# A change to a kernel

A Trainium2 kernel in raw Bass. Each change is traced through the code before it is run; then its result is given, and at the end why.

## The inputs

From the reference program:

~~~python
kernel_name = 'mk_dlrm_tower_d1_rec_r8_18a944'
~~~

The reference program's inputs, by name, type and shape:

~~~text
dense_ctx: float32 [512, 16]
ids: int32 [512, 32]
tbl_0: float32 [1250, 64]
tbl_1: float32 [12500, 64]
tbl_2: float32 [1250, 64]
tbl_3: float32 [1250, 64]
tbl_4: float32 [1000, 64]
tbl_5: float32 [1250, 64]
tbl_6: float32 [12500, 64]
tbl_7: float32 [1000, 64]
tbl_8: float32 [1000, 64]
tbl_9: float32 [12500, 64]
tbl_10: float32 [12500, 64]
tbl_11: float32 [125000, 64]
tbl_12: float32 [125000, 64]
tbl_13: float32 [125000, 64]
tbl_14: float32 [12500, 64]
tbl_15: float32 [1250, 64]
tbl_16: float32 [1000, 64]
tbl_17: float32 [1250, 64]
tbl_18: float32 [1250, 64]
tbl_19: float32 [1250, 64]
tbl_20: float32 [12500, 64]
tbl_21: float32 [12500, 64]
tbl_22: float32 [1250, 64]
tbl_23: float32 [1250, 64]
tbl_24: float32 [1250, 64]
tbl_25: float32 [1000, 64]
tbl_26: float32 [1250, 64]
tbl_27: float32 [1250, 64]
tbl_28: float32 [1250, 64]
tbl_29: float32 [1000, 64]
tbl_30: float32 [1250, 64]
tbl_31: float32 [1000, 64]
W_top1: float32 [512, 512]
b_top1: float32 [512]
W_top2: float32 [512, 256]
b_top2: float32 [256]
W_top3: float32 [256, 1]
L0_rec_kernel: float32 [64, 496, 64]
~~~

## The kernel

This version passes the check below.

~~~python
from contextlib import ExitStack
import numpy as np
import concourse.bass as bass
from concourse import mybir
from concourse.alu_op_type import AluOpType as ALU
F32, F32R, I32 = mybir.dt.float32, mybir.dt.float32r, mybir.dt.int32
ACT = mybir.ActivationFunctionType
P = 128
BATCH, FIELDS, EMBED = 512, 32, 64
DENSE, HID1, HID2 = 16, 512, 256
NB = BATCH // P
GROUPS = FIELDS // 2
PSUM_BANKS, BANK = 8, 512
BLOCKS = [(j, pair) for j in range(1, FIELDS) for pair in range((j + 1) // 2)]
NBLOCKS = len(BLOCKS)
UNIT = 2
UNITS = [(j, pair, min(UNIT, (j + 1) // 2 - pair)) for j in range(1, FIELDS)
         for pair in range(0, (j + 1) // 2, UNIT)]
NUNITS = len(UNITS)
FIRST_BLOCK = [sum(u[2] for u in UNITS[:k]) for k in range(NUNITS + 1)]
UNITS_THROUGH = [sum(u[0] <= j for u in UNITS) for j in range(FIELDS)]
CHUNK = 64
CHUNKS = NBLOCKS // CHUNK
STRIPS = 4
SEL_W = 62
K_GROUP = 16
K_GROUPS = NBLOCKS // K_GROUP
K_STAGES = 3
K_RING = 8
ROW_RING = 16
M_RING = 3
T_RING = 3
COPY_RING = 2
P_RING = 7
LAG = 3
LO_LAG = 1
EARLY = 5
def unit_of_block(t):
    return next(k for k in range(NUNITS) if FIRST_BLOCK[k + 1] > t)
OPERANDS_AFTER, LO_AFTER = {-1: [0, 1]}, {-1: [0, 1]}
for _f in range(2, FIELDS):
    _last = UNITS_THROUGH[_f - 1] - 1
    _first = UNITS_THROUGH[_f - 2]
    OPERANDS_AFTER.setdefault(_last if _f <= EARLY else _first, []).append(_f)
    LO_AFTER.setdefault(_last if _f <= EARLY else min(_first + LO_LAG, _last), []).append(_f)
SPLIT_AFTER = {-1: [0, 1]}
for _g in range(2, K_GROUPS):
    _at = UNITS_THROUGH[_g - 1] - 1 if _g < K_RING else unit_of_block(K_GROUP * (_g - K_RING + 1) + 8)
    SPLIT_AFTER.setdefault(_at, []).append(_g)
GATHERED = 22
def on_pool(k):
    return UNITS[k][0] >= GATHERED and k % 4 == 3
def pool_units(k):
    return sum(on_pool(i) for i in range(k + 1))
def dve_units(k):
    return k + 1 - pool_units(k)
def tower(nc, ids, tables, kernel_t, consts, w1, dense_t, b1, w2, b2, w3, y):
    ctx = ExitStack()
    with ctx:
        def sb(name, shape, dt=F32):
            return ctx.enter_context(nc.sbuf_tensor(name, shape, dt))
        def ps(name, shape):
            return ctx.enter_context(nc.psum_tensor(name, shape, F32))
        def sem(name):
            return ctx.enter_context(nc.semaphore(name))
        idx = sb("idx", [P, FIELDS * NB], I32)
        rows = sb("rows", [P, ROW_RING, NB, EMBED])
        const = sb("const", [P, P + SEL_W])
        identity, selector = const[:, 0:P], const[:, P:P + SEL_W]
        rows_twice = sb("rows_twice", [P, 2, NB, 2, EMBED])
        e_pair = sb("e_pair", [P, GROUPS, BATCH])
        e_hi = sb("e_hi", [P, M_RING, BATCH], F32R)
        e_lo = sb("e_lo", [P, M_RING, BATCH], F32R)
        k_stage = sb("k_stage", [P, K_STAGES, K_GROUP // 2, P])
        k_split = sb("k_split", [P, K_RING * K_GROUP // 2, 2, P], F32R)
        t_copy = sb("t_copy", [P, COPY_RING, UNIT * BATCH])
        prod = sb("prod", [P, P_RING, UNIT * BATCH])
        z_sb = sb("z_sb", [P, CHUNKS, BATCH])
        dense_sb = sb("dense_sb", [P, BATCH])
        w1_sb = sb("w1_sb", [P, CHUNKS + 1, HID1])
        w2_sb = sb("w2_sb", [P, HID1 // P, HID2])
        w3_sb = sb("w3_sb", [P, HID2 // P])
        b1_sb = sb("b1_sb", [P, HID1 // P])
        b2_sb = sb("b2_sb", [P, HID2 // P])
        h1_sb = rows[:, 0:8].rearrange("p (m f) t e -> p m (f t e)", m=4)
        h2_sb = rows[:, 8:12].rearrange("p (m f) t e -> p m (f t e)", m=2)
        y_sb = rows[0:1, 12:14].rearrange("p f t e -> p (f t e)")
        t_ps = ps("t_ps", [P, T_RING * UNIT, BANK])
        tr_ps = ps("tr_ps", [P, NB, P])
        z_ps = ps("z_ps", [P, BANK])
        ids_arrived = sem("ids_arrived")
        const_arrived = sem("const_arrived")
        weights_arrived = sem("weights_arrived")
        rows_arrived = [sem(f"rows_arrived_{f}") for f in range(FIELDS)]
        k_arrived = [sem(f"k_arrived_{s}") for s in range(K_STAGES)]
        k_hi_done = sem("k_hi_done")
        k_lo_done = sem("k_lo_done")
        doubled = sem("doubled")
        transposed = sem("transposed")
        e_hi_done = sem("e_hi_done")
        e_pair_done = sem("e_pair_done")
        e_lo_done = sem("e_lo_done")
        t_done = sem("t_done")
        t_copied = sem("t_copied")
        prod_done = sem("prod_done")
        pool_prod_done = sem("pool_prod_done")
        summed = sem("summed")
        z_done = sem("z_done")
        h1_ready, h1_act = sem("h1_ready"), sem("h1_act")
        h2_ready, h2_act = sem("h2_ready"), sem("h2_act")
        y_ready, y_done, y_stored = sem("y_ready"), sem("y_done"), sem("y_stored")
        block = ctx.enter_context(nc.Block())
        def halves(g):
            ring = (g % K_RING) * (K_GROUP // 2)
            at = slice(ring, ring + K_GROUP // 2)
            return g % K_STAGES, at, ((slice(0, 64), slice(64, 128), 0), (slice(64, 128), slice(0, 64), 1))
        def wait_for_sum(engine, k):
            if k >= P_RING:
                engine.wait_ge(summed, -(-FIRST_BLOCK[k - P_RING + 1] // STRIPS))
        def freed_units(g):
            return unit_of_block(K_GROUP * (g - K_RING + 1) - 1) + 1
        @block.sync
        def _(sp):
            sp.dma_start(idx[:], ids).then_inc(ids_arrived, 16)
            sp.dma_start(const[:], consts).then_inc(const_arrived, 16)
            for g in range(K_GROUPS):
                if g >= K_STAGES:
                    sp.wait_ge(k_lo_done, 2 * (g - K_STAGES + 1))
                n = K_GROUP // 2
                sp.dma_start(k_stage[:, g % K_STAGES], kernel_t[:, g * n:(g + 1) * n, :]).then_inc(
                    k_arrived[g % K_STAGES], 16)
                if g == K_STAGES:
                    for dst, src in ((w1_sb, w1), (w2_sb, w2), (w3_sb, w3), (b1_sb, b1), (b2_sb, b2),
                                     (dense_sb, dense_t)):
                        sp.dma_start(dst[:], src).then_inc(weights_arrived, 16)
            sp.wait_ge(y_done, 1)
            sp.dma_start(y, y_sb).then_inc(y_stored, 16)
            sp.wait_ge(y_stored, 16)
        @block.gpsimd
        def _(pool):
            pool.wait_ge(ids_arrived, 16)
            for f in range(FIELDS):
                if f >= ROW_RING:
                    pool.wait_ge(doubled, f - ROW_RING + 1)
                for t in range(NB):
                    at = f * NB + t
                    nc.gpsimd.indirect_dma_start(
                        out=rows[:, f % ROW_RING, t, :], out_offset=None, in_=tables[f],
                        in_offset=bass.IndirectOffsetOnAxis(ap=idx[:, at:at + 1], axis=0),
                    ).then_inc(rows_arrived[f], 16)
            for f in range(FIELDS):
                pool.wait_ge(rows_arrived[f], 16 * NB)
            for k in range(NUNITS):
                if on_pool(k):
                    j, pair, n = UNITS[k]
                    pool.wait_ge(t_copied, pool_units(k))
                    wait_for_sum(pool, k)
                    nc.gpsimd.tensor_tensor(
                        prod[:, k % P_RING, 0:n * BATCH], t_copy[:, pool_units(k) % COPY_RING, 0:n * BATCH],
                        e_pair[:, pair:pair + n, :].rearrange("p n b -> p (n b)"), ALU.mult).then_inc(
                            pool_prod_done, 1)
        @block.scalar
        def _(act):
            def double(f):
                act.wait_ge(rows_arrived[f], 16 * NB)
                if f >= 2:
                    act.wait_ge(transposed, f - 1)
                nc.scalar.copy(rows_twice[:, f % 2],
                               rows[:, f % ROW_RING].unsqueeze(2).broadcast_to([P, NB, 2, EMBED])).then_inc(doubled, 1)
            def operands(f):
                act.wait_ge(transposed, f + 1)
                half = slice(64 * (f % 2), 64 * (f % 2) + 64)
                nc.scalar.copy(e_pair[half, f // 2, :], tr_ps[half].rearrange("p t b -> p (t b)")).then_inc(
                    e_pair_done, 1)
                if f >= 1:
                    if f > M_RING:
                        act.wait_ge(t_done, UNITS_THROUGH[f - M_RING])
                    nc.scalar.copy(e_hi[:, f % M_RING, :], tr_ps[:].rearrange("p t b -> p (t b)")).then_inc(
                        e_hi_done, 1)
            def split(g):
                stage, at, parts = halves(g)
                act.wait_ge(k_arrived[stage], 16 * (g // K_STAGES + 1))
                if g >= K_RING:
                    act.wait_ge(t_done, freed_units(g))
                for here, _, col in parts:
                    nc.scalar.copy(k_split[here, at, col, :], k_stage[here, stage]).then_inc(k_hi_done, 1)
            double(0)
            double(1)
            for k in range(-1, NUNITS):
                if k >= 0 and on_pool(k):
                    n = UNITS[k][2]
                    bank = UNIT * (k % T_RING)
                    act.wait_ge(t_done, k + 1)
                    if pool_units(k) > COPY_RING:
                        act.wait_ge(pool_prod_done, pool_units(k) - COPY_RING)
                    nc.scalar.copy(t_copy[:, pool_units(k) % COPY_RING, 0:n * BATCH],
                                   t_ps[:, bank:bank + n, :].rearrange("p n b -> p (n b)")).then_inc(t_copied, 1)
                for f in OPERANDS_AFTER.get(k, ()):
                    operands(f)
                for g in SPLIT_AFTER.get(k, ()):
                    split(g)
                for f in OPERANDS_AFTER.get(k, ()):
                    if 0 < f < FIELDS - 1:
                        double(f + 1)
                done = FIRST_BLOCK[max(k - LAG, 0)] // CHUNK
                before = FIRST_BLOCK[max(k - 1 - LAG, 0)] // CHUNK
                for c in range(before, done):
                    act.wait_ge(summed, (c + 1) * CHUNK // STRIPS)
                    nc.scalar.copy(z_sb[:, c, :], z_ps[:]).then_inc(z_done, 1)
            act.wait_ge(summed, NBLOCKS // STRIPS)
            nc.scalar.copy(z_sb[:, CHUNKS - 1, :], z_ps[:]).then_inc(z_done, 1)
            act.wait_ge(weights_arrived, 16 * 6)
            for m in range(0, HID1 // P, 2):
                act.wait_ge(h1_ready, m + 1)
                nc.scalar.activation(h1_sb[:, m, :], t_ps[:, m, :], ACT.Relu, bias=b1_sb[:, m:m + 1]).then_inc(
                    h1_act, 1)
            act.wait_ge(h2_ready, 1)
            nc.scalar.activation(h2_sb[:, 0, :], t_ps[:, 4, :], ACT.Relu, bias=b2_sb[:, 0:1]).then_inc(h2_act, 1)
            act.wait_ge(y_ready, 1)
            nc.scalar.copy(y_sb, z_ps[0:1, :]).then_inc(y_done, 1)
        @block.vector
        def _(dve):
            def operands(f):
                if f >= 1:
                    dve.wait_ge(e_hi_done, f)
                    nc.vector.tensor_tensor(
                        e_lo[:, f % M_RING, :], tr_ps[:].rearrange("p t b -> p (t b)"),
                        e_hi[:, f % M_RING, :].bitcast(F32), ALU.subtract).then_inc(e_lo_done, 1)
            def split(g):
                stage, at, parts = halves(g)
                for n, (here, there, col) in enumerate(parts):
                    dve.wait_ge(k_hi_done, 2 * g + n + 1)
                    nc.vector.tensor_tensor(k_split[there, at, col, :], k_stage[here, stage],
                                            k_split[here, at, col, :].bitcast(F32),
                                            ALU.subtract).then_inc(k_lo_done, 1)
            for k in range(-1, NUNITS):
                if k >= 0 and not on_pool(k):
                    j, pair, n = UNITS[k]
                    if pair + n == (j + 1) // 2 or pair == 0:
                        dve.wait_ge(e_pair_done, min(2 * (pair + n), j + 1))
                    wait_for_sum(dve, k)
                    dve.wait_ge(t_done, k + 1)
                    bank = UNIT * (k % T_RING)
                    nc.vector.tensor_tensor(
                        prod[:, k % P_RING, 0:n * BATCH], t_ps[:, bank:bank + n, :].rearrange("p n b -> p (n b)"),
                        e_pair[:, pair:pair + n, :].rearrange("p n b -> p (n b)"), ALU.mult).then_inc(prod_done, 1)
                for f in LO_AFTER.get(k, ()):
                    operands(f)
                for g in SPLIT_AFTER.get(k, ()):
                    split(g)
            dve.wait_ge(weights_arrived, 16 * 6)
            for m in range(1, HID1 // P, 2):
                dve.wait_ge(h1_ready, m + 1)
                nc.vector.tensor_scalar(h1_sb[:, m, :], t_ps[:, m, :], b1_sb[:, m:m + 1], 0.0, ALU.add,
                                        ALU.max).then_inc(h1_act, 1)
            dve.wait_ge(h2_ready, 2)
            nc.vector.tensor_scalar(h2_sb[:, 1, :], t_ps[:, 5, :], b2_sb[:, 1:2], 0.0, ALU.add,
                                    ALU.max).then_inc(h2_act, 1)
        @block.tensor
        def _(pe):
            def transpose(f):
                if f >= 1:
                    pe.wait_ge(e_pair_done, f)
                if f >= 2:
                    pe.wait_ge(e_lo_done, f - 1)
                pe.wait_ge(doubled, f + 1)
                for t in range(NB):
                    last = nc.tensor.transpose(tr_ps[:, t, :], rows_twice[:, f % 2, t].rearrange("p h e -> p (h e)"),
                                               identity)
                last.then_inc(transposed, 1)
            def sum_up(first):
                chunk, within = divmod(first, CHUNK)
                if chunk and not within:
                    pe.wait_ge(z_done, chunk)
                last_unit = unit_of_block(first + STRIPS - 1)
                pe.wait_ge(prod_done, dve_units(last_unit))
                if pool_units(last_unit):
                    pe.wait_ge(pool_prod_done, pool_units(last_unit))
                r = within // STRIPS
                for s in range(STRIPS):
                    k = unit_of_block(first + s)
                    col = (first + s - FIRST_BLOCK[k]) * BATCH
                    last = nc.tensor.matmul(
                        z_ps[32 * s:32 * s + 32, :], selector[:, SEL_W - 32 - 2 * r:SEL_W - 2 * r],
                        prod[:, k % P_RING, col:col + BATCH], start=(within == 0),
                        stop=(within == CHUNK - STRIPS))
                last.then_inc(summed, 1)
            pe.wait_ge(const_arrived, 16)
            sums = 0
            for k in range(-1, NUNITS):
                if k >= 0:
                    j, pair, n = UNITS[k]
                    if pair == 0:
                        pe.wait_ge(e_lo_done, j)
                    if k >= T_RING:
                        if on_pool(k - T_RING):
                            pe.wait_ge(t_copied, pool_units(k - T_RING))
                        else:
                            pe.wait_ge(prod_done, dve_units(k - T_RING))
                    for i in range(n):
                        t = FIRST_BLOCK[k] + i
                        if t % K_GROUP == 0:
                            pe.wait_ge(k_lo_done, 2 * (t // K_GROUP + 1))
                        tile = k_split[:, t // 2 % (K_RING * K_GROUP // 2), t % 2, :]
                        bank = t_ps[:, UNIT * (k % T_RING) + i, :]
                        nc.tensor.matmul(bank, tile, e_hi[:, j % M_RING, :], start=True, stop=False)
                        last = nc.tensor.matmul(bank, tile, e_lo[:, j % M_RING, :], start=False, stop=True)
                    last.then_inc(t_done, 1)
                for f in OPERANDS_AFTER.get(k, ()):
                    transpose(f)
                while sums + STRIPS <= FIRST_BLOCK[max(k - LAG + 1, 0)]:
                    sum_up(sums)
                    sums += STRIPS
            while sums < NBLOCKS:
                sum_up(sums)
                sums += STRIPS
            pe.wait_ge(weights_arrived, 16 * 6)
            pe.wait_ge(z_done, CHUNKS)
            for m in range(HID1 // P):
                cols = slice(m * P, (m + 1) * P)
                nc.tensor.matmul(t_ps[:, m, :], w1_sb[:, CHUNKS, cols], dense_sb[:], start=True, stop=False)
                for c in range(CHUNKS):
                    last = nc.tensor.matmul(t_ps[:, m, :], w1_sb[:, c, cols], z_sb[:, c, :], start=False,
                                            stop=(c == CHUNKS - 1))
                last.then_inc(h1_ready, 1)
            pe.wait_ge(h1_act, HID1 // P)
            for m in range(HID2 // P):
                for c in range(HID1 // P):
                    last = nc.tensor.matmul(t_ps[:, 4 + m, :], w2_sb[:, c, m * P:(m + 1) * P], h1_sb[:, c, :],
                                            start=(c == 0), stop=(c == HID1 // P - 1))
                last.then_inc(h2_ready, 1)
            pe.wait_ge(h2_act, HID2 // P)
            for c in range(HID2 // P):
                last = nc.tensor.matmul(z_ps[0:1, :], w3_sb[:, c:c + 1], h2_sb[:, c, :], start=(c == 0),
                                        stop=(c == HID2 // P - 1))
            last.then_inc(y_ready, 1)
def kernel(**inputs):
    import concourse.bacc as bacc
    from concourse.bass_utils import run_bass_kernel_spmd
    pair_index = {}
    for i in range(FIELDS):
        for j in range(i + 1, FIELDS):
            pair_index[i, j] = len(pair_index)
    ids = np.asarray(inputs["ids"]).reshape(NB, P, FIELDS).transpose(1, 2, 0).reshape(P, FIELDS * NB)
    k_in = np.asarray(inputs["L0_rec_kernel"])
    w1_in = np.asarray(inputs["W_top1"])
    k_t = np.zeros((P, NBLOCKS // 2, 2, EMBED), k_in.dtype)
    w1 = np.zeros((CHUNKS + 1, P, HID1), w1_in.dtype)
    for t, (j, pair) in enumerate(BLOCKS):
        for h in range(2):
            i = 2 * pair + h
            if i < j:
                n = pair_index[i, j]
                k_t[64 * (t % 2):64 * (t % 2) + 64, t // 2, h, :] = k_in[:, n, :]
                within = t % CHUNK
                w1[t // CHUNK, 32 * (within % STRIPS) + 2 * (within // STRIPS) + h] = w1_in[n]
    w1[CHUNKS, 0:DENSE] = w1_in[len(pair_index):]
    dense_in = np.asarray(inputs["dense_ctx"])
    dense_t = np.zeros((P, BATCH), dense_in.dtype)
    dense_t[0:DENSE] = dense_in.T
    consts = np.zeros((P, P + SEL_W), np.float32)
    consts[:, 0:P] = np.eye(P)
    consts[0:64, P + 30] = 1.0
    consts[64:128, P + 31] = 1.0
    arrays = {
        "ids": ids,
        **{f"table_{f}": np.asarray(inputs[f"tbl_{f}"]) for f in range(FIELDS)},
        "kernel_t": k_t.reshape(P, NBLOCKS // 2, 2 * EMBED),
        "consts": consts,
        "w1": w1.transpose(1, 0, 2),
        "dense_t": dense_t,
        "b1": np.asarray(inputs["b_top1"]).reshape(HID1 // P, P).T,
        "w2": np.asarray(inputs["W_top2"]).reshape(HID1 // P, P, HID2).transpose(1, 0, 2),
        "b2": np.asarray(inputs["b_top2"]).reshape(HID2 // P, P).T,
        "w3": np.asarray(inputs["W_top3"]).reshape(HID2 // P, P).T,
    }
    arrays = {n: np.ascontiguousarray(a) for n, a in arrays.items()}
    nc = bacc.Bacc("TRN2", target_bir_lowering=False, num_devices=1)
    ap = {n: nc.dram_tensor(n, a.shape, mybir.dt.from_np(a.dtype), kind="ExternalInput").ap()
          for n, a in arrays.items()}
    y = nc.dram_tensor("y", (1, BATCH), F32, kind="ExternalOutput").ap()
    tower(nc, ap["ids"], [ap[f"table_{f}"] for f in range(FIELDS)], ap["kernel_t"], ap["consts"], ap["w1"],
          ap["dense_t"], ap["b1"], ap["w2"], ap["b2"], ap["w3"], y)
    result = run_bass_kernel_spmd(nc, [arrays], core_ids=[0])
    return np.asarray(result.results[0]["y"]).reshape(BATCH, 1)
~~~

## The check

Each version is built for the chip and then run in the instruction-level simulator with its race detector on. The run must end, and the outputs must be finite and agree with the reference within bounds. A version can fail by a data race, a semaphore race, a deadlock, NaN or inf, wrong values, a read of memory that it has not written, or a refusal by the build. The simulator fills memory that was never written with NaN and refuses most reads of bytes that still belong to an earlier tile.

## Change 1, to the kernel above

~~~diff
--- before.py
+++ after.py
@@ -28,21 +28,22 @@
 K_STAGES = 3
 K_RING = 8
 ROW_RING = 16
-M_RING = 3
+M_RING = 4
 T_RING = 3
 COPY_RING = 2
 P_RING = 7
 LAG = 3
 LO_LAG = 1
+LEAD = 3
 EARLY = 5
 def unit_of_block(t):
     return next(k for k in range(NUNITS) if FIRST_BLOCK[k + 1] > t)
 OPERANDS_AFTER, LO_AFTER = {-1: [0, 1]}, {-1: [0, 1]}
 for _f in range(2, FIELDS):
     _last = UNITS_THROUGH[_f - 1] - 1
-    _first = UNITS_THROUGH[_f - 2]
-    OPERANDS_AFTER.setdefault(_last if _f <= EARLY else _first, []).append(_f)
-    LO_AFTER.setdefault(_last if _f <= EARLY else min(_first + LO_LAG, _last), []).append(_f)
+    _at = _last if _f <= EARLY else max(_last - LEAD, UNITS_THROUGH[EARLY - 1])
+    OPERANDS_AFTER.setdefault(_at, []).append(_f)
+    LO_AFTER.setdefault(min(_at + LO_LAG, _last), []).append(_f)
 SPLIT_AFTER = {-1: [0, 1]}
 for _g in range(2, K_GROUPS):
     _at = UNITS_THROUGH[_g - 1] - 1 if _g < K_RING else unit_of_block(K_GROUP * (_g - K_RING + 1) + 8)
~~~

### Trace

1. The diff, hunk by hunk.
- `M_RING = 4`: `e_hi` and `e_lo` gain one slot each. The slot index `f % M_RING` and the wait `act.wait_ge(t_done, UNITS_THROUGH[f - M_RING])` shift.
- `LEAD = 3`: a new constant, read only in the schedule loop.
- `_at` replaces `_first`: the keys of `OPERANDS_AFTER` and `LO_AFTER` move. This touches `tr_ps`, `rows_twice`, and semaphores `doubled`, `transposed`, `e_pair_done`, `e_hi_done`, `e_lo_done`.

2. Space for `M_RING`, in bytes per partition. idx 512, rows 16384, const 760, rows_twice 4096, e_pair 32768, e_hi 8192, e_lo 8192, k_stage 12288, k_split 65536, t_copy 8192, prod 28672, z_sb 8192 (256 blocks, 4 chunks), dense 2048, w1 10240, w2 4096, w3/b1/b2 32. The total is 210200. The Trainium skill's SBUF page gives about 208 KiB usable, so about 2,600 bytes remain. It fits, apart from small padding on a few tiny tensors.

3. Is the reuse of `e_hi` and `e_lo` slots still guarded with four slots? For f = 5, slot 1 last held f = 1. ACT waits for `t_done` >= `UNITS_THROUGH[1]` = 1, the last unit of j = 1. For f = 4, slot 0 was never written, because `if f >= 1` skips f = 0. For f = 31 the wait is `UNITS_THROUGH[27]`, the end of j = 27, which used slot 3. DVE writes `e_lo` only after `dve.wait_ge(e_hi_done, f)`, so it inherits the same wait. PE reads both by `j % M_RING`. The ring itself is sound.

4. The new keys need unit counts. Fields 1 to 4 have 1, 1, 2, 2 blocks, so one unit each; j = 5 to 8 have two units each; j = 9 to 12 three. Hence `UNITS_THROUGH` is 1, 2, 3, 4, 6, 8, 10, 12, 15 for j = 1 to 9.
- f = 2..5: `_last` = 0, 1, 2, 3, unchanged.
- f = 6: `_last` = 5, `_at` = max(2, 4) = 4.
- f = 7: `_last` = 7, `_at` = max(4, 4) = 4.
- f = 8: max(6, 4) = 6. f = 9: 8. f = 10: 11.
- f = 31: `_last` = 127, `_at` = 124.

So `OPERANDS_AFTER[4]` = [6, 7]: two fields share one key. In the old code these were 4 and 6. `LO_AFTER` gives f = 6 min(5, 5) = 5 and f = 7 min(5, 7) = 5.

5. Can ACT pass k = 4 with two fields in the list? Its order there is `operands(6)`, `operands(7)`, any split, then the second loop `double(7)`, `double(8)`. Earlier, at k = 3, `operands(5)` was followed by `double(6)`, so `doubled` can stand at 7 on reaching k = 4. `operands(7)` begins with `act.wait_ge(transposed, f + 1)`, which is `transposed` >= 8. That eighth increment comes only from PE's `transpose(7)`, which holds `pe.wait_ge(doubled, f + 1)`, `doubled` >= 8. The eighth `doubled` is `double(7)`, issued by ACT after `operands(7)`. ACT waits on PE and PE waits on ACT: a closed cycle.

The key -1 also holds two fields, [0, 1], but `double(0)` and `double(1)` precede the loop there, so that place does not lock.

6. Does a second cycle stand independently on the PE and DVE side? After unit 4, PE runs `transpose(6)`, then `transpose(7)` with `pe.wait_ge(e_lo_done, f - 1)`, at least 6. The sixth increment is DVE's `operands(6)`, placed after DVE's unit 5. DVE's unit 5 waits `dve.wait_ge(t_done, k + 1)`, at least 6. PE has issued units 0 to 4 only, five increments, and unit 5 lies behind `transpose(7)`. This one also cannot be satisfied.

7. Could another engine supply these increments? `doubled` is incremented only in ACT's `double`, and `e_lo_done` only in DVE's `operands`. Pool work on products starts at `GATHERED = 22`, so unit 5 belongs to DVE. No alternative source exists.

8. Remaining places, briefly. From f = 8 on each key holds a single field, and `LO_AFTER` keys (7 for f = 8, 9 for f = 9) stay before `_last`. These are never reached, and nothing before k = 4 changed except slot numbers, which step 3 covers.

9. Weighing: the ring growth fits and stays guarded. The key collision at unit 4 gives two cycles that hold on every schedule, since they depend only on program order and semaphore counts. The forecast is that the run stops with ACT, PE and DVE blocked, with no earlier race or wrong read found.

Verdict before the run: it deadlocks (chance of passing: 2 in 100).

### Result

The version deadlocked.

~~~text
DeadlockException: Deadlock detected!
simulate(): machine quiescent with 12 timeline(s) still parked — deadlock:
  Core 0: DVE waits for PE, PE waits for DVE.
  Core 0: DVE is stuck at I-977 (TensorTensor, kernel.py:245): t_done (Sem145) is 5 and must be >= 6. PE I-1539 (Matmult, kernel.py:308) would add 1, but comes 6 instructions after I-1532, where PE is stuck; 130 more instructions would add to it.
  Core 0: PE is stuck at I-1532 (EventSemaphore, just before kernel.py:269): e_lo_done (Sem144) is 5 and must be >= 6. DVE I-979 (TensorTensor, kernel.py:227) would add 1, but comes 1 instruction after I-977, where DVE is stuck; 25 more instructions would add to it.
  Core 0: SP is stuck at I-76 (DMACopy, kernel.py:131): k_lo_done (Sem139) is 12 and must be >= 14. DVE I-983 (TensorTensor, kernel.py:234) would add 1, but comes 3 instructions after I-977, where DVE is stuck; 19 more inst
~~~

## Trying a fix

Step 6 found it: DVE stops in unit 5 at `t_done` 5 of 6, and PE in `transpose(7)` at `e_lo_done` 5 of 6. SP's 12 of 14 follows; its line is cut. Step 5's ACT cycle shares key 4, so field 7 needs the next key.

~~~diff
--- before.py
+++ after.py
@@ -42,5 +42,5 @@
 for _f in range(2, FIELDS):
     _last = UNITS_THROUGH[_f - 1] - 1
-    _at = _last if _f <= EARLY else max(_last - LEAD, UNITS_THROUGH[EARLY - 1])
+    _at = _last if _f <= EARLY else max(_last - LEAD, UNITS_THROUGH[EARLY - 1] + _f - EARLY - 1)
     OPERANDS_AFTER.setdefault(_at, []).append(_f)
     LO_AFTER.setdefault(min(_at + LO_LAG, _last), []).append(_f)
~~~

Fields 6, 7, 8, 9 get keys 4, 5, 6, 8, and later keys stay. ACT issues `double(7)` at unit 4, before `transpose(7)`. The lower-part keys become 5, 6, 7, so DVE needs only unit 5 before `transpose(7)` and unit 6 before `transpose(8)`, both already issued. The risk is that tight equality; `wait_for_sum` starts at unit 7, so it adds no wait there. Space is unchanged. A pass is expected. Chance of passing: 94 in 100.

The patched version passed the check.

The run confirms that moving field 7 from key 4 to key 5 removes both cycles, and that the four-slot ring and the later keys hold in the simulator; the patched version was not run on a chip. The patch cures the fault. It gives up one unit of lead for field 7 alone, whose transpose now leads `_last` by two units instead of three. The formula shows no other colliding key.

## Why change 1 failed

The deciding rule comes from the code's waits and program order: a field's transpose on PE may not precede the last unit that DVE must finish before it writes the previous field's low part, and ACT must have doubled the field's rows before it waits for that transpose.

Before the change, `_first` kept fields 6 and 7 at units 4 and 6, with DVE's key 5 between them, so both conditions held. A chip would hang too (not run): the Trainium skill's hang page lists unsatisfiable semaphore waits as a cause.

The trace in hindsight. The forecast before the first run was right, and step 6 decided it. Step 5's ACT cycle also follows from the code, but the visible message does not name it; the patched version removes it as well. The recount gives 210200 bytes, keys 4 and 4, DVE keys 5 and 5, and 127 and 124 for f = 31. The deadlock settled nothing about step 3's ring reuse at later fields; the patched version reached them and passed. Step 8 says that only slot numbers changed before unit 4, which is not exact: with `M_RING = 4`, field 4 also loses its `t_done` wait and field 5 waits for `UNITS_THROUGH[1]` in place of `UNITS_THROUGH[2]`. Step 3 shows that both are safe.

To carry over. When a schedule table moves work earlier on several in-order engines, compare the keys across the engines and check, for every wait, that nothing ahead of the awaited increment on its own engine needs, directly or through another engine, work that lies behind that wait. Keys that two fields share are the first place to look, but keys that differ can break the rule too.
